# A change to a kernel

A Trainium2 kernel in raw Bass. Each change is traced through the code before it is run; then its result is given, and at the end why.

## The inputs

From the reference program:

~~~python
kernel_name = 'mk_adaln_attn_ffn_d2_seqx_r8_6e4ce1'
~~~

The reference program's inputs, by name, type and shape:

~~~text
x: float32 [8, 256, 128]
cond_1024: float32 [8, 128]
L0_cond_WQ_w: float32 [128, 1024]
L0_cond_WQ_b: float32 [1024]
L0_cond_WK_w: float32 [128, 1024]
L0_cond_WK_b: float32 [1024]
L0_cond_WV_w: float32 [128, 1024]
L0_cond_WV_b: float32 [1024]
L0_cond_WO_w: float32 [1024, 128]
L0_cond_WO_b: float32 [128]
L0_attn_Wqkv: float32 [128, 3072]
L0_attn_Wout: float32 [1024, 128]
L0_attn_bout: float32 [128]
L0_cond2_W_ir: float32 [128, 128]
L0_cond2_W_iz: float32 [128, 128]
L0_cond2_W_in: float32 [128, 128]
L0_cond2_b_ir: float32 [128]
L0_cond2_b_iz: float32 [128]
L0_cond2_b_in: float32 [128]
L0_cond2_W_hr: float32 [128, 128]
L0_cond2_W_hz: float32 [128, 128]
L0_cond2_W_hn: float32 [128, 128]
L0_cond2_b_hn: float32 [128]
L0_ffn_router_w: float32 [8, 128]
L0_ffn_W1: float32 [8, 128, 512]
L0_ffn_b1: float32 [8, 512]
L0_ffn_W2: float32 [8, 512, 128]
L0_ffn_b2: float32 [8, 128]
L1_cond_W: float32 [128, 256]
L1_cond_b: float32 [128]
L1_cond_alpha: float32 [128]
L1_attn_w_q12: float32 [128, 256]
L1_attn_w_k12: float32 [128, 256]
L1_attn_w_v: float32 [128, 128]
L1_attn_lambda_q1: float32 [128]
L1_attn_lambda_k1: float32 [128]
L1_attn_lambda_q2: float32 [128]
L1_attn_lambda_k2: float32 [128]
L1_cond2_weight: float32 [128, 128]
L1_ffn_gate_w: float32 [8, 128]
L1_ffn_wg: float32 [8, 512, 128]
L1_ffn_wu: float32 [8, 512, 128]
L1_ffn_wd: float32 [8, 128, 512]
~~~

## The kernel

This version passes the check below. Parts that the changes do not touch are left out, as marked.

~~~python
from contextlib import ExitStack
import concourse.bass as bass
from concourse import mybir
F32 = mybir.dt.float32
BF16 = mybir.dt.bfloat16
I32 = mybir.dt.int32
ACT = mybir.ActivationFunctionType
ALU = mybir.AluOpType
AX = mybir.AxisListType
P = 128
B, T, D = 8, 256, 128
TOK = B * T
NBLK = TOK // P
HEADS, HD = 16, 64
INNER = HEADS * HD
NC = INNER // P
E = 8
# ... lines 18 to 23 stand in the diff
                      ("lq1", 1), ("lk1", 1), ("lq2", 1), ("lk2", 1), ("b1", E * NF), ("cond", B),
                      ("router", E), ("gate", E), ("b2_0", 1)):
    ROWS[_name] = (_at, _count)
    _at += _count
NROWS = _at
class Net:
    pass
def allocate(nc, ctx):
    n = Net()
    def sb(name, shape, dt=F32):
        return ctx.enter_context(nc.sbuf_tensor(name, shape, dt))
    n.sb = sb
    n.xT = sb("xT", [P, TOK])
    n.cols = sb("cols", [P, P])
# ... lines 38 to 44 stand in the diff
    n.wq12 = sb("wq12", [P, 2 * D])
# ... lines 46 to 52 stand in the diff
    n.load_x = ctx.enter_context(nc.semaphore("load_x"))
    n.load_local = ctx.enter_context(nc.semaphore("load_local"))
    n.load_later = ctx.enter_context(nc.semaphore("load_later"))
# ... lines 56 to 62 stand in the diff
             ("bo", a["L0_cond_WO_b"]), ("bout", a["L0_attn_bout"]),
             ("alpha", a["L1_cond_alpha"]), ("lq1", a["L1_attn_lambda_q1"]), ("lk1", a["L1_attn_lambda_k1"]),
             ("lq2", a["L1_attn_lambda_q2"]), ("lk2", a["L1_attn_lambda_k2"])]
    with ExitStack() as local:
        def sem(name):
            return local.enter_context(nc.semaphore(name))
        rows_done = sem("rows_done"); ident_base = sem("ident_base"); ident_done = sem("ident_done")
        x_turned = sem("x_turned"); x_kept = sem("x_kept")
        rows = local.enter_context(nc.sbuf_tensor("rows", [NROWS, P], F32))
# ... lines 72 to 74 left out
        with nc.Block() as block:
            @block.sync
            def _(sp):
                for name, src in small:
                    r0, k = ROWS[name]
                    sp.dma_start(rows[r0:r0 + k, :], src.rearrange("(r d) -> r d", d=P)).then_inc(n.load_small, 16)
                r0, k = ROWS["b1"]
                sp.dma_start(rows[r0:r0 + k, :], a["L0_ffn_b1"].rearrange("e (c f) -> (e c) f", f=P)).then_inc(n.load_small, 16)
                for name, src in (("cond", "cond_1024"), ("router", "L0_ffn_router_w"), ("gate", "L1_ffn_gate_w")):
                    r0, k = ROWS[name]
                    sp.dma_start(rows[r0:r0 + k, :], a[src]).then_inc(n.load_small, 16)
                r0 = ROWS["b2_0"][0]
                sp.dma_start(rows[r0:r0 + 1, :], a["L0_ffn_b2"][0:1, :]).then_inc(n.load_small, 16)
            @block.scalar
            def _(act):
                act.dma_start(xtok[:, :, :], a["x"].rearrange("b (i p) d -> p (b i) d", p=P)).then_inc(n.load_x, 16)
                for dst, key in ((wk, "L0_cond_WK_w"), (wv, "L0_cond_WV_w"), (wq, "L0_cond_WQ_w")):
                    act.dma_start(dst[:, :], a[key]).then_inc(n.load_local, 16)
# ... lines 93 to 98 left out
                nc.scalar.activation(n.cols[:, 0:NROWS], turn_rows[:, :], ACT.Copy)
            @block.gpsimd
            def _(pool):
                pool.memset(n.ident[:, :], 0.0).then_inc(ident_base, 1)
                pool.wait_ge(ident_base, 1)
                pool.affine_select(out=n.ident[:, :], in_=n.ident[:, :], compare_op=ALU.not_equal, fill=1.0,
                                   base=0, pattern=[[-1, P]], channel_multiplier=1).then_inc(ident_done, 1)
                pool.wait_ge(ident_done, 1)
                pool.tensor_copy(n.identb[:, :], n.ident[:, :])
# ... lines 108 to 113 stand in the diff
                pe.wait_ge(ident_done, 1)
                pe.wait_ge(n.load_x, 16)
                for g in range(NBLK // 4):
                    if g >= 2:
                        pe.wait_ge(x_kept, g - 1)
                    for i in range(4):
                        mm = nc.tensor.transpose(turn[g % 2][:, i, :], xtok[:, 4 * g + i, :], n.ident[:, :])
                    mm.then_inc(x_turned, 1)
                pe.wait_ge(n.load_small, 16 * (len(small) + 5))
                nc.tensor.transpose(turn_rows[:, :], rows[:, :], n.ident[0:NROWS, 0:NROWS]).then_inc(rows_done, 1)
def local_attention(nc, n, a, yB, wq, wk, wv, wo, wqkv, wout):
    J = 3
    GB = 2
    W = GB * T
    NG = B // GB
    STEPS = NG * NC
# ... lines 130 to 133 left out
    SCALE = float(HD) ** -0.5
    with ExitStack() as local:
        def sb(name, shape, dt=F32):
            return local.enter_context(nc.sbuf_tensor(name, shape, dt))
        def ps(name, shape, dt=F32):
            return local.enter_context(nc.psum_tensor(name, shape, dt))
        def sem(name):
            return local.enter_context(nc.semaphore(name))
# ... lines 142 to 165 left out
        pj = [ps(f"pj{i}", [P, W]) for i in range(2)]
        bc = [ps(f"bc{i}", [P, W]) for i in range(2)]
        sc = ps("sc", [P, W])
        y_ps = ps("y_ps", [P, W])
        tok = ps("tok", [P, W])
        tr = ps("tr", [2 * 3 * HR, 2, W], BF16)
# ... lines 172 to 183 left out
        with nc.Block() as block:
            @block.sync
            def _(sp):
                sp.dma_start(wqkv[:, :], a["L0_attn_Wqkv"]).then_inc(n.load_linear, 16)
                sp.dma_start(wout[:, :, :], a["L0_attn_Wout"].rearrange("(c p) d -> p c d", p=P)).then_inc(n.load_linear, 16)
                for i, key in enumerate(("L0_cond2_W_ir", "L0_cond2_W_iz", "L0_cond2_W_in",
# ... lines 190 to 199 stand in the diff
                pool.memset(pick[:, :, :, :, :], 0.0).then_inc(const_a, 1)
                done = 1
                for j in range(J):
                    for part in range(3):
                        pool.wait_ge(const_a, done)
                        pool.affine_select(out=pick[:, j, :, :, :], in_=pick[:, j, :, :, :], compare_op=ALU.not_equal,
                                           fill=1.0, base=-HR * part - 3 * HR * (j % 2), pattern=[[-2, NC], [-1, 2], [0, HD]],
                                           channel_multiplier=1).then_inc(const_a, 1)
                        done += 1
            @block.tensor
            def _(pe):
# ... lines 211 to 216 left out
                def project(s, i):
                    if s >= STEPS:
                        return
                    g, c = divmod(s, NC)
# ... lines 221 to 439 left out
            def _(dve):
# ... lines 441 to 465 left out
                def product(s):
# ... lines 467 to 472 left out
                    three = bass.AP(one.tensor, one.offset, [one.ap[0], (1, J), *one.ap[1:]])
# ... lines 474 to 513 left out
                rows = prob[:, :, :, :].rearrange("p i j e -> p (i j) e")
# ... lines 515 to 523 left out
                def part_last(g):
                    dve.wait_ge(soft, 9 * g + 8)
                    nc.vector.tensor_tensor(rest2[:, :, :], rest1[:, :, :], parts[:, :, 1, :], ALU.subtract).then_inc(soft, 1)
# ... lines 527 to 580 left out
def linear_attention(nc, n, yB, wqkv, wout):
    SEG = T // P
# ... lines 583 to 585 left out
    W = P + 2
    GROUPS = ((0, 1, 2), (3, 4, 5), (6, 7))
    NG = len(GROUPS)
    with ExitStack() as local:
        def sb(name, shape, dt=F32):
            return local.enter_context(nc.sbuf_tensor(name, shape, dt))
        def ps(name, shape):
            return local.enter_context(nc.psum_tensor(name, shape, F32))
        def sem(name):
            return local.enter_context(nc.semaphore(name))
        kk = [sb(f"kk{i}", [P, SEG, INNER]) for i in range(2)]
        vv = [sb(f"vv{i}", [P, SEG, NC, W]) for i in range(2)]
# ... lines 598 to 603 left out
        heads = sb("l_heads", [P, SEG, INNER])
        headsT = sb("l_headsT", [P, NC, T])
        mask = sb("mask", [P, W])
        pj = [ps(f"lpj{i}", [P, 512]) for i in range(2)]
        kv_ps = [ps(f"kv_ps{i}", [P, 3, W]) for i in range(2)]
        att_ps = [ps(f"att_ps{i}", [P, 3, W]) for i in range(2)]
        t_ps = ps("lt_ps", [P, 4, P])
        out_ps = ps("out_ps", [P, T])
# ... lines 612 to 615 left out
        def kind(i):
            if i >= ELU:
                return "v", i - ELU
            return ("k", "q")[i // 2 % 2], 2 * (i // 4) + i % 2
        def elu_target(b, i):
            what, j = kind(i)
# ... lines 622 to 628 stand in the diff
                def project(b, i):
                    if b >= B:
                        return
                    g = PIECES * b + i
                    if g >= 2:
# ... lines 634 to 646 left out
                def key_values(b, j):
# ... lines 648 to 650 left out
                    for k, c in enumerate(GROUPS[j]):
                        for i in range(SEG):
                            mm = nc.tensor.matmul(kv_ps[g % 2][:, k, :], kk[b % 2][:, i, P * c:P * c + P],
                                                  vv[b % 2][:, i, c, :], start=(i == 0), stop=(i == SEG - 1))
                    mm.then_inc(kv_done, 1)
                def attend(b, j):
                    i, grp = divmod(j, NG)
                    g = 2 * NG * b + j
                    pe.wait_ge(kv_kept, NG * b + grp + 1)
# ... lines 660 to 665 left out
                def turn(b, j):
                    i, half = divmod(j, 2)
                    pe.wait_ge(normed, 2 * NG * b + NG * i + (2, 3)[half])
# ... lines 669 to 708 left out
            def _(act):
                act.wait_ge(const, 1)
                def keep(b, i):
# ... lines 712 to 731 left out
                def keep_turned(b, j):
                    i, half = divmod(j, 2)
# ... lines 734 to 754 left out
            def _(dve):
# ... lines 756 to 774 left out
                def keep_key_values(b, j):
# ... lines 776 to 780 left out
                    nc.vector.tensor_tensor(kv[:, c:c + k, :], kv_ps[g % 2][:, 0:k, :],
                                            mask[:, :].unsqueeze(1).broadcast_to([P, k, W]), ALU.mult).then_inc(kv_kept, 1)
                def normalise(b, j):
                    i, grp = divmod(j, NG)
# ... lines 785 to 814 left out
def gru_scan(nc, n, a, hist, w1, w2, diffT, logits):
    G = P // B
    GROUPS = T // G
    JOBS = GROUPS * E
    SEG = T // P
    FILL = 16
    b10, b20, r0 = ROWS["b1"][0], ROWS["b2_0"][0], ROWS["router"][0]
    with ExitStack() as local:
        def sb(name, shape, dt=F32):
            return local.enter_context(nc.sbuf_tensor(name, shape, dt))
        def sem(name):
            return local.enter_context(nc.semaphore(name))
        def ps(name, shape):
            return local.enter_context(nc.psum_tensor(name, shape, F32))
# ... lines 829 to 848 stand in the diff
        choice_kept = sem("g_choice_kept"); bias_in = sem("g_bias_in"); bias_kept = sem("g_bias_kept"); back_in = sem("g_back_in"); kept = sem("g_kept")
        def gate_slot(pre, s):
            return pre[s // G % 2][:, B * (s % G):B * (s % G) + B]
        def n_slot(s):
            return pre_n[s // G % 2][:, 16 * (s % G):16 * (s % G) + 16]
        def second(ap):
            return ap.rearrange("p (b two) -> p two b", two=2)[:, 1]
        def first(ap):
            return ap.rearrange("p (b two) -> p two b", two=2)[:, 0]
        def at_step(s):
# ... lines 859 to 867 stand in the diff
                sp.dma_start(w1[:, :, :], a["L0_ffn_W1"].rearrange("e d f -> d e f")).then_inc(n.load_experts, 16)
                sp.dma_start(w2[:, :, :, :], a["L0_ffn_W2"].rearrange("e (f p) d -> p e f d", p=P)).then_inc(n.load_experts, 16)
            @block.gpsimd
            def _(pool):
                pool.memset(hist[:, 16 * 40:], 0.0).then_inc(hist_zero, 1)
            @block.tensor
            def _(pe):
                pe.wait_ge(n.load_later, n.later_loads)
                pe.wait_ge(const, 4)
                def inputs(g, i):
                    if g >= 2 and i == 0:
                        pe.wait_ge(state, G * (g - 1) + 1)
                    nv = pre_n[g % 2][:, 0:256].rearrange("p (x two) -> p two x", two=2)
                    rv, zv = pre_r[g % 2][:, 0:P], pre_z[g % 2][:, 0:P]
                    out = (rv, zv, nv[:, 1], nv[:, 0], rv, zv, nv[:, 1])[i]
# ... lines 883 to 965 stand in the diff
                act.preload_act_table(ACT.Sigmoid)
                act.wait_ge(const, 4)
# ... lines 968 to 995 stand in the diff
                V.memset(hist[:, 0:16 * 40], 0.0).then_inc(const, 1)
                dve.wait_ge(const, 4)
                V.tensor_copy(second(at_step(0)), n.condT).then_inc(state, 1)
                dve.wait_ge(state, 1)
                def choose(g, k):
                    dve.wait_ge(logits_in, g + 1)
# ... lines 1002 to 1018 stand in the diff
                    dve.wait_ge(y_in, v + 1)
                    if e == 0:
                        if g:
                            dve.wait_ge(back_in, g)
                        V.tensor_copy(y0[:, :], y_ps)
                        dve.wait_ge(choosing, 4 * (g + 1))
                        V.tensor_scalar(diff[:, :], y_ps, choice[:, 0:1], None, ALU.mult).then_inc(summed, 1)
                    else:
                        dve.wait_ge(summed, v)
                        V.scalar_tensor_tensor(diff[:, :], y_ps, choice[:, e:e + 1], diff[:, :],
                                               ALU.mult, ALU.add).then_inc(summed, 1)
# ... lines 1030 to 1075 stand in the diff
    with ExitStack() as local:
        def sb(name, shape, dt=F32):
            return local.enter_context(nc.sbuf_tensor(name, shape, dt))
        def sem(name):
            return local.enter_context(nc.semaphore(name))
        wide = [P, NBLK, E]
        score, prob, mark, chosen = (sb(k, wide) for k in ("r_score", "r_prob", "r_mark", "r_chosen"))
        top, total, best, first = (sb(k, [P, NBLK]) for k in ("r_top", "r_total", "r_best", "r_first"))
# ... lines 1084 to 1088 left out
        iota_m8 = sb("iota_m8", [P, E])
        before = sb("before", [P, P])
# ... lines 1091 to 1096 left out
        rank, kept = sb("r_rank", [P, NBLK]), sb("r_kept", [P, NBLK])
# ... lines 1098 to 1102 left out
        diag_done = sem("r_diag_done"); spread = sem("r_spread"); totals_in = sem("r_totals"); totals_kept = sem("r_totals_kept"); adding = sem("r_adding"); summed = sem("r_summed"); added_in = sem("r_added_in");
        with ExitStack() as early:
            tp = early.enter_context(nc.psum_tensor("tp", [3 * E, TOK], BF16))
            tq = early.enter_context(nc.psum_tensor("tq", [3 * E, TOK], BF16))
            with nc.Block() as block:
                @block.gpsimd
                def _(pool):
                    pool.memset(before[:, :], 1.0).then_inc(const, 1)
                    pool.tensor_scalar(iota_m8[:, :], n.iota8[:, :], -float(E), None, ALU.add).then_inc(const, 1)
                    pool.wait_ge(const, 2)
                    pool.affine_select(out=before[:, :], in_=before[:, :], compare_op=ALU.is_gt, fill=0.0,
                                       base=0, pattern=[[-1, P]], channel_multiplier=1).then_inc(const, 1)
                    pool.memset(ones[:, :], 1.0)
                    pool.memset(zeros[:, :], 0.0)
                @block.scalar
                def _(act):
                    act.preload_act_table(ACT.Exp)
                    act.wait_ge(step, 2)
                    nc.scalar.activation(prob[:, :, :], score[:, :, :], ACT.Exp).then_inc(exp_done, 1)
                    act.wait_ge(turned, 2)
                    nc.scalar.activation(partsT[:, :], tp[:, :], ACT.Copy).then_inc(turned_kept, 1)
                @block.tensor
                def _(pe):
                    for src, dst, ready in ((picks, tq, 6), (parts, tp, 14)):
                        pe.wait_ge(step, ready)
                        for i in range(NBLK):
                            mm = nc.tensor.transpose(dst[:, P * i:P * i + P],
                                                     src[:, i, :, :].rearrange("p k e -> p (k e)"), n.identb[:, :])
                        mm.then_inc(turned, 1)
                @block.vector
                def _(dve):
                    at = [0]
                    def done(ins):
                        at[0] += 1
                        ins.then_inc(step, 1)
# ... lines 1138 to 1161 left out
        PIECE = 1024
        pieces = [(i, c0, min(PIECE, TOK - c0), k) for i in range(NBLK) for k, c0 in enumerate(range(P * i, TOK, PIECE))]
        NP = len(pieces)
        with ExitStack() as middle:
            rows = [middle.enter_context(nc.psum_tensor(f"rows{i}", [P, PIECE], F32)) for i in range(3)]
# ... lines 1167 to 1197 left out
                def _(act):
                    act.wait_ge(totals_in, 1)
                    nc.scalar.activation(cum[0][:, E:], totals[:, 0:(NBLK - 1) * E], ACT.Copy).then_inc(totals_kept, 1)
# ... lines 1201 to 1251 left out
            def _(pe):
                for m in range(4):
                    pe.wait_ge(diag_done, m + 1)
                    nc.tensor.matmul(keptB[m][:, :], ones[:, :], diag[:, 4 * m:4 * m + 4, :].rearrange("p i t -> p (i t)"),
                                     start=True, stop=True).then_inc(spread, 1)
            @block.gpsimd
            def _(pool):
                for m in range(2):
                    pool.wait_ge(added_in, m + 1)
                    x = n.xT[:, :].rearrange("p (t b) -> p t b", b=B)[:, :, 2 * m:2 * m + 2]
                    pool.tensor_tensor(x, added[m][:, :].rearrange("p (t b) -> p t b", b=2), x, ALU.add)
# ... lines 1263 to 1275 left out
def gate_scan(nc, n, a, s2, qk, vt, xt, wb, wgT, wuT, wdT):
    G = 32
# ... lines 1278 to 1284 left out
    SCALE = float(D) ** -0.25
    MOD_EPS = 1e-8
    plan, at = {}, 0
    def put(earliest, items):
        nonlocal at
        at = max(at, earliest)
# ... lines 1291 to 1304 left out
    with ExitStack() as local:
        def sb(name, shape, dt=F32):
            return local.enter_context(nc.sbuf_tensor(name, shape, dt))
        def sem(name):
            return local.enter_context(nc.semaphore(name))
# ... lines 1310 to 1318 left out
        pre = [local.enter_context(nc.psum_tensor(f"s_pre{i}", [P, 512], F32)) for i in range(2)]
# ... lines 1320 to 1322 left out
        spare = local.enter_context(nc.psum_tensor("spare", [P, 512], F32))
# ... lines 1324 to 1332 left out
        def second(ap):
            return ap.rearrange("p (b two) -> p two b", two=2)[:, 1]
        with nc.Block() as block:
            @block.sync
            def _(sp):
                sp.sem_clear(n.early_sems)
                for j, (key, dst, e) in enumerate(jobs):
                    if j >= RAW:
                        sp.wait_ge(jobs_turned, j - RAW + 1)
                    src = a[key][e]
                    src = src.rearrange("(f p) h -> p f h", p=P) if dst is not wdT else src.rearrange("h (f i) -> h f i", i=P)
                    sp.dma_start(raw[j % RAW][:, :, :], src).then_inc(ld[j % RAW], 16)
# ... lines 1345 to 1364 left out
            def _(pe):
# ... lines 1366 to 1379 left out
                for s in range(T):
# ... lines 1381 to 1396 left out
                    if s in plan:
# ... lines 1398 to 1405 left out
                        elif kind == "x":
                            for j in range(2):
                                tokens = n.xT[:, :].rearrange("p (t b) -> p b t", b=B)[:, k, P * j:P * j + P]
# ... lines 1409 to 1418 left out
                        else:
                            for j in range(2):
                                states = s2[:, B:B + B * P].rearrange("p (t b) -> p b t", b=B)[:, 2 * k + j]
# ... lines 1422 to 1427 left out
            def _(act):
# ... lines 1429 to 1432 left out
                for s in range(T):
# ... lines 1434 to 1444 left out
                    if s - 1 in plan:
                        i, kind, p, k = plan[s - 1]
                        act.wait_ge(pj_in, i + 1)
                        scale = 1.0
# ... lines 1449 to 1453 left out
                        elif kind == "w":
                            out, src, scale = wb[:, k, :], pj[i % 2][:, 0:D + E], ys[:, k:k + 1]
                        elif kind == "qk":
                            scale = -SCALE if k < 2 else 1.0
# ... lines 1458 to 1483 left out
def diff_attention(nc, n, s2, qk, vt, xt, wb, mt, mrow):
# ... lines 1485 to 1487 left out
    SEG = T // P
# ... lines 1489 to 1492 left out
    with ExitStack() as local:
        def sb(name, shape, dt=F32):
            return local.enter_context(nc.sbuf_tensor(name, shape, dt))
        def ps(name):
            return local.enter_context(nc.psum_tensor(name, [P, 512], F32))
        def sem(name):
            return local.enter_context(nc.semaphore(name))
# ... lines 1500 to 1505 left out
        diff = [sb(f"diff{i}", [P, T]) for i in range(2)]
        diffT = [sb(f"diffT{i}", [P, SEG, P]) for i in range(2)]
# ... lines 1508 to 1527 left out
        with nc.Block() as block:
# ... lines 1529 to 1543 left out
            def _(pe):
# ... lines 1545 to 1551 left out
                for i, row in enumerate(("lk1", "lk2")):
                    r0 = ROWS[row][0]
                    mm = nc.tensor.matmul(o_ps[0][:, i:i + 1], lq[:, i, :], n.cols[:, r0:r0 + 1], start=True, stop=True)
                mm.then_inc(lam_in, 1)
                def values(k):
# ... lines 1557 to 1561 left out
                    for j in range(2):
                        states = s2[:, B * (P + 1):B * (T + 1)].rearrange("p (t b) -> p b t", b=B)[:, 2 * k + j]
# ... lines 1564 to 1623 left out
            def _(act):
# ... lines 1625 to 1642 left out
                def keep(u):
                    act.wait_ge(t_in, u + 1)
                    if u >= 2:
                        act.wait_ge(o_in, u - 1)
                    nc.scalar.activation(diffT[u % 2][:, :, :], t_ps[u % 2], ACT.Copy).then_inc(t_kept, 1)
# ... lines 1648 to 1662 left out
            def _(dve):
                V = nc.vector
                for i, row in enumerate(("lq1", "lq2")):
                    r0 = ROWS[row][0]
# ... lines 1667 to 1724 left out
            def _(sp):
                for b in range(B):
                    sp.wait_ge(m_kept, b + 1)
                    sp.dma_start(mrow[T * b:T * b + T, :].rearrange("(i p) d -> p i d", p=P),
                                 mt[:, SEG * b:SEG * b + SEG, 0:D]).then_inc(n.m_stored, 16)
def sparse_experts(nc, n, xt, mt, mrow, yrow, wgT, wuT, wdT, out):
# ... lines 1731 to 1739 left out
    with ExitStack() as local:
        def sb(name, shape, dt=F32):
            return local.enter_context(nc.sbuf_tensor(name, shape, dt))
        def ps(name, shape, dt=F32):
            return local.enter_context(nc.psum_tensor(name, shape, dt))
        def sem(name):
            return local.enter_context(nc.semaphore(name))
        y0, y1 = sb("y_top", [P, NBLK, D]), sb("y_next", [P, NBLK, D])
        val, mark, one, two, both = (sb(k, wide) for k in ("m_val", "m_mark", "m_one", "m_two", "m_both"))
        v1, v2, first, gap, p_exp, p_sum, p_top, p_next = (sb(k, [P, NBLK]) for k in (
            "m_v1", "m_v2", "m_first", "m_gap", "m_exp", "m_sum", "m_ptop", "m_pnext"))
        iota_m8 = sb("m_iota", [P, E])
# ... lines 1752 to 1768 left out
        xT = [sb(f"xgT{i}", [P, P]) for i in range(3)]
        gate = [sb(f"x_gate{i}", [P, FF]) for i in range(2)]
        hid = [sb(f"x_hid{i}", [P, FF]) for i in range(2)]
# ... lines 1772 to 1776 left out
        y_ps = bank_a[:, 0, :]
# ... lines 1778 to 2078 left out
            w1 = mid.enter_context(nc.sbuf_tensor("w1", [P, E, FF], F32))
            w2 = mid.enter_context(nc.sbuf_tensor("w2e", [P, E, NF, D], F32))
            hist = mid.enter_context(nc.sbuf_tensor("hist", [P, 16 * (T + P // B)], F32))
# ... lines 2082 to 2106 left out
    for name, value in inputs.items():
# ... lines 2108 to 2113 left out
~~~

## The check

Each version is built for the chip and then run in the instruction-level simulator with its race detector on. The run must end, and the outputs must be finite and agree with the reference within bounds. A version can fail by a data race, a semaphore race, a deadlock, NaN or inf, wrong values, a read of memory that it has not written, or a refusal by the build. The simulator fills memory that was never written with NaN and refuses most reads of bytes that still belong to an earlier tile.

## Change 1, to the kernel above

~~~diff
--- before.py
+++ after.py
@@ -18,6 +18,7 @@
 FF = 512
 NF = FF // P
 CAPACITY = -(-TOK * 5 // (E * 4))
+SPLIT = 32
 ROWS = {}
 _at = 0
 for _name, _count in (("bq", NC), ("bk", NC), ("bv", NC), ("bo", 1), ("bout", 1), ("alpha", 1),
@@ -38,7 +39,9 @@
     n.ident = sb("ident", [P, P])
     n.identb = sb("identb", [P, P], BF16)
     n.gru_w = sb("gru_w", [P, 6, P])
-    n.gru_b = sb("gru_b", [1, 4, P])
+    n.gru_b = sb("gru_b", [2 * SPLIT + 1, 4, P])
+    n.bias_parts = sb("bias_parts", [P, 5, P], BF16)
+    n.ones_b = sb("ones_b", [P, P], BF16)
     n.ones_row = sb("ones_row", [1, P])
     n.b_l1 = sb("b_l1", [1, P])
     n.l1w = sb("l1w", [P, 2 * D])
@@ -46,7 +49,7 @@
     n.wk12 = sb("wk12", [P, 2 * D])
     n.wv1 = sb("wv1", [P, D])
     n.wmod = sb("wmod", [P, D])
-    n.b2 = sb("b2", [E, D])
+    n.b2 = sb("b2", [2 * SPLIT + E, D])
     n.iota8 = sb("iota8", [P, E])
     n.condT = n.cols[:, ROWS["cond"][0]:ROWS["cond"][0] + B]
     n.load_small = ctx.enter_context(nc.semaphore("load_small"))
@@ -56,7 +59,7 @@
     n.load_experts = ctx.enter_context(nc.semaphore("load_experts"))
     n.m_stored = ctx.enter_context(nc.semaphore("m_stored"))
     n.load_linear = ctx.enter_context(nc.semaphore("load_linear"))
-    n.later_loads = 16 * 17
+    n.later_loads = 16 * 27
     return n
 def setup(nc, n, a, wq, wk, wv, wo):
     small = [("bq", a["L0_cond_WQ_b"]), ("bk", a["L0_cond_WK_b"]), ("bv", a["L0_cond_WV_b"]),
@@ -108,6 +111,8 @@
                 for e in range(E):
                     pool.memset(n.iota8[:, e:e + 1], float(e))
                 pool.memset(n.ones_row[:, :], 1.0)
+                pool.memset(n.ones_b[:, :], 1.0)
+                pool.memset(n.bias_parts[:, :, :], 0.0)
                 pool.memset(n.cols[:, NROWS:P], 0.0)
             @block.tensor
             def _(pe):
@@ -190,10 +195,11 @@
                                          "L0_cond2_W_hr", "L0_cond2_W_hz", "L0_cond2_W_hn")):
                     sp.dma_start(n.gru_w[:, i, :], a[key]).then_inc(n.load_later, 16)
                 for i, key in enumerate(("L0_cond2_b_hn", "L0_cond2_b_ir", "L0_cond2_b_iz", "L0_cond2_b_in")):
-                    sp.dma_start(n.gru_b[:, i, :], a[key].rearrange("(r d) -> r d", r=1)).then_inc(n.load_later, 16)
+                    for r in range(0, 3 * SPLIT, SPLIT):
+                        sp.dma_start(n.gru_b[r:r + 1, i, :], a[key].rearrange("(r d) -> r d", r=1)).then_inc(n.load_later, 16)
                 sp.dma_start(n.b_l1[:, :], a["L1_cond_b"].rearrange("(r d) -> r d", r=1)).then_inc(n.load_later, 16)
                 for dst, key in ((n.l1w, "L1_cond_W"), (n.wq12, "L1_attn_w_q12"), (n.wk12, "L1_attn_w_k12"),
-                                 (n.wv1, "L1_attn_w_v"), (n.wmod, "L1_cond2_weight"), (n.b2, "L0_ffn_b2")):
+                                 (n.wv1, "L1_attn_w_v"), (n.wmod, "L1_cond2_weight"), *((n.b2[r:r + E, :], "L0_ffn_b2") for r in range(0, 3 * SPLIT, SPLIT))):
                     sp.dma_start(dst[:, :], a[key]).then_inc(n.load_later, 16)
             @block.gpsimd
             def _(pool):
@@ -622,7 +628,29 @@
             if what == "k":
                 return kk[b % 2][:, j // 2, 512 * (j % 2):512 * (j % 2) + 512]
             return qq[b % 2][:, 2 * j:2 * j + 2, :].rearrange("p c t -> p (c t)")
+        bias_high = sb("bias_high", [2 * SPLIT + E, 4, P], BF16)
+        bias_rest = sb("bias_rest", [2 * SPLIT + E, 4, P])
+        bias_split = sem("bias_split")
         with nc.Block() as block:
+            @block.gpsimd
+            def _(pool):
+                pool.wait_ge(n.load_later, n.later_loads)
+                done = 0
+                for width, count, at in ((1, 4, 0), (E, 1, 4)):
+                    for part in range(3):
+                        rows = slice(SPLIT * part, SPLIT * part + width)
+                        value = n.gru_b[rows, :, :] if at == 0 else n.b2[rows, :].unsqueeze(1)
+                        high, rest = bias_high[rows, 0:count, :], bias_rest[rows, 0:count, :]
+                        for _ in range(part):
+                            pool.tensor_copy(high, value).then_inc(bias_split, 1)
+                            done += 1
+                            pool.wait_ge(bias_split, done)
+                            pool.tensor_tensor(rest, value, high, ALU.subtract).then_inc(bias_split, 1)
+                            done += 1
+                            pool.wait_ge(bias_split, done)
+                            value = rest
+                        pool.tensor_copy(n.bias_parts[rows, at:at + count, :], value).then_inc(bias_split, 1)
+                        done += 1
             @block.tensor
             def _(pe):
                 pe.wait_ge(n.load_linear, 32)
@@ -829,20 +857,19 @@
         pre_r = [ps(f"pre_r{i}", [P, 512]) for i in range(2)]
         pre_z = [ps(f"pre_z{i}", [P, 512]) for i in range(2)]
         pre_n = [ps(f"pre_n{i}", [P, 512]) for i in range(2)]
-        h_ps = ps("gh_ps", [P, NF, P])
-        y_bank = ps("gy_ps", [P, 4, P])
-        y_ps, turn_ps, diff_ps, logits_ps = (y_bank[:, i, :] for i in range(4))
-        rz = [sb(f"rz{i}", [P, 32]) for i in range(2)]
+        h_ps = ps("gh_ps", [P, 4, P])[:, 0:2, :]
+        y_ps = ps("gy_ps", [P, 512])[:, 0:P]
+        reset = [sb(f"reset{i}", [P, 16]) for i in range(2)]
         narg = [sb(f"narg{i}", [P, 16]) for i in range(2)]
-        keepz = [sb(f"keepz{i}", [P, 16]) for i in range(2)]
+        fresh = [sb(f"fresh{i}", [P, 16]) for i in range(2)]
         mix = [sb(f"mix{i}", [P, 16]) for i in range(2)]
         hid = [sb(f"ghid{i}", [P, NF, P]) for i in range(2)]
         diff, y0 = sb("g_diff", [P, D]), sb("g_y0", [P, D])
-        top, mark, first_e, choice = sb("g_top", [P, 1]), sb("g_mark", [P, E]), sb("g_first", [P, 1]), sb("g_choice", [P, E])
-        choiceT = sb("g_choiceT", [E, P])
+        top, mark, first_e, choice = sb("g_top", [P, 1]), sb("g_mark", [P, E]), sb("g_first", [P, 1]), sb("g_choice", [P, P])
+        choiceT = sb("g_choiceT", [P, P], BF16)
         iota_m8, zero_hot = sb("g_iota", [P, E]), sb("g_zero_hot", [P, E])
         const = sem("g_const"); r_pre = sem("r_pre"); z_pre = sem("z_pre"); n_pre = sem("n_pre")
-        r_done = sem("r_done"); z_done = sem("z_done"); narg_done = sem("narg_done"); n_done = sem("n_done"); z_used = sem("z_used")
+        r_done = sem("r_done"); z_done = sem("z_done"); narg_done = sem("narg_done"); n_done = sem("n_done"); mixed = sem("mixed")
         state = sem("state"); hist_zero = sem("hist_zero"); all_logits = sem("all_logits")
         h_in = sem("g_h_in"); h_done = sem("g_h_done"); y_in = sem("g_y_in"); summed = sem("g_summed")
         logits_in = sem("g_logits"); choosing = sem("g_choosing"); choice_in = sem("g_choice_in")
@@ -859,9 +886,11 @@
             return hist[:, 16 * s:16 * s + 16]
         def tokens(g):
             return second(hist[:, 16 * (G * g + 1):16 * (G * (g + 1) + 1)])
-        def jobs_at(s):
-            return divmod(s - G, G)
-        STEPS = T + G + 5
+        def spare(grp, k):
+            at = P * (k + 1)
+            return pre_r[grp % 2][:, at:at + P]
+        HALVES = 2 * JOBS
+        STEPS = T + G + 4
         with nc.Block() as block:
             @block.sync
             def _(sp):
@@ -883,83 +912,79 @@
                     if i < 3:
                         lhsT, rhs = n.gru_w[:, i, :], n.xT[:, P * g:P * g + P]
                     else:
-                        lhsT, rhs = n.gru_b[:, i - 3, :], n.ones_row[:, :]
+                        lhsT, rhs = n.bias_parts[:, i - 3, :], n.ones_b[:, :]
                     nc.tensor.matmul(out, lhsT, rhs, start=(i < 3), stop=False, skip_group_check=True)
-                def hidden(v):
-                    g, e = divmod(v, E)
-                    if v:
-                        pe.wait_ge(h_done, NF * v)
-                    for f in range(NF):
-                        mm = nc.tensor.matmul(h_ps[:, f, :], w1[:, e, P * f:P * f + P], tokens(g), start=True, stop=True)
+                def hidden(u):
+                    v, half = divmod(u, 2)
+                    grp, e = divmod(v, E)
+                    if u == 0:
+                        pe.wait_ge(n.load_experts, 32)
+                    else:
+                        pe.wait_ge(h_done, 2 * u)
+                    for f in (2 * half, 2 * half + 1):
+                        mm = nc.tensor.matmul(h_ps[:, f % 2, :], w1[:, e, P * f:P * f + P], tokens(grp), start=True, stop=True)
                     mm.then_inc(h_in, 1)
-                def output(v):
-                    g, e = divmod(v, E)
-                    pe.wait_ge(h_done, NF * (v + 1))
-                    if v:
+                def output(u):
+                    v, half = divmod(u, 2)
+                    e = v % E
+                    pe.wait_ge(h_done, 2 * (u + 1))
+                    if half == 0 and v:
                         pe.wait_ge(summed, v)
-                    for f in range(NF):
+                    for f in (2 * half, 2 * half + 1):
                         mm = nc.tensor.matmul(y_ps, hid[v % 2][:, f, :], w2[:, e, f, :], start=(f == 0), stop=(f == NF - 1))
-                    mm.then_inc(y_in, 1)
+                    if half:
+                        mm.then_inc(y_in, 1)
                 def work(s):
-                    g, k = jobs_at(s)
-                    if g < 0:
+                    if s < G:
                         for _ in range(FILL):
                             nc.tensor.matmul(y_ps, n.identb[:, :], n.identb[:, :], start=True, stop=True)
                         return
-                    v = (s - G) // 2
-                    if k % 2 == 0 and v < JOBS:
-                        if v == 0:
-                            pe.wait_ge(n.load_experts, 32)
-                        hidden(v)
-                    if s == G + 3:
-                        pe.wait_ge(choosing, 2)
-                    if k % 2 == 1 and 0 <= v - 1 < JOBS:
-                        output(v - 1)
-                    if k == 1 and g < GROUPS:
-                        if g:
-                            pe.wait_ge(bias_kept, g)
-                        nc.tensor.matmul(logits_ps, tokens(g), n.cols[:, :], start=True, stop=True).then_inc(logits_in, 1)
-                    if k == 3 and g:
-                        pe.wait_ge(summed, E * g)
-                        if g < GROUPS:
-                            pe.wait_ge(choosing, 4 * g + 2)
-                        nc.tensor.transpose(diff_ps, diff[:, :], n.ident[:, :])
-                        nc.tensor.transpose(turn_ps, y0[:, :], n.ident[:, :]).then_inc(back_in, 1)
-                    if k == 5 and g < GROUPS:
-                        pe.wait_ge(choosing, 4 * (g + 1))
-                        if g:
-                            pe.wait_ge(kept, 2 * g)
-                        nc.tensor.transpose(turn_ps[0:E, :], choice[:, :], n.ident[:, :]).then_inc(choice_in, 1)
-                    if k == 7 and g < GROUPS:
-                        pe.wait_ge(choice_kept, g + 1)
-                        nc.tensor.matmul(turn_ps, n.b2[:, :], choiceT[:, :], start=True, stop=True).then_inc(bias_in, 1)
+                    grp, k = divmod(s - G, G)
+                    if s - G < HALVES:
+                        hidden(s - G)
+                    if 0 <= s - G - 1 < HALVES:
+                        output(s - G - 1)
+                    if k == 0 and grp < GROUPS:
+                        nc.tensor.matmul(spare(grp, 2)[:, 0:E], tokens(grp), n.cols[:, r0:r0 + E], start=True, stop=True).then_inc(logits_in, 1)
+                    if k == 2 and grp < GROUPS:
+                        pe.wait_ge(choosing, 4 * (grp + 1))
+                        nc.tensor.transpose(spare(grp, 2), choice[:, :], n.ident[:, :]).then_inc(choice_in, 1)
+                    if k == 2 and grp:
+                        pe.wait_ge(summed, E * grp)
+                        nc.tensor.transpose(spare(grp, 1), diff[:, :], n.ident[:, :])
+                        nc.tensor.transpose(spare(grp, 0), y0[:, :], n.ident[:, :]).then_inc(back_in, 1)
+                    if k == 5 and grp < GROUPS:
+                        pe.wait_ge(choice_kept, grp + 1)
+                        pe.wait_ge(kept, 2 * grp)
+                        nc.tensor.matmul(spare(grp, 2), n.bias_parts[:, 4, :], choiceT[:, :], start=True, stop=True).then_inc(bias_in, 1)
                 for i in range(7):
                     inputs(0, i)
                 for s in range(STEPS):
                     if s < T:
                         h = second(hist[:, 16 * s:16 * (s + G)]).rearrange("p (s b) -> p s b", b=B)
-                        at = 16 * (s % G)
                         at8 = B * (s % G)
-                        r_out, z_out = (pre[s // G % 2][:, at8:at8 + P].rearrange("p (s b) -> p s b", b=B) for pre in (pre_r, pre_z))
-                        n_out = first(pre_n[s // G % 2][:, at:at + 16 * G]).rearrange("p (s b) -> p s b", b=B)
+                        z_out = pre_z[s // G % 2][:, at8:at8 + P].rearrange("p (s b) -> p s b", b=B)
+                        now = second(at_step(s))
                         if s == 24:
                             pe.wait_ge(hist_zero, 1)
                         pe.wait_ge(state, s + 1)
-                        for out, i, ready in ((r_out, 3, r_pre), (n_out, 5, n_pre), (z_out, 4, z_pre)):
-                            nc.tensor.matmul(out, n.gru_w[:, i, :], h, start=False, stop=True,
+                        for out, i, rhs, ready in ((gate_slot(pre_r, s), 3, now, r_pre), (first(n_slot(s)), 5, now, n_pre),
+                                                   (z_out, 4, h, z_pre)):
+                            nc.tensor.matmul(out, n.gru_w[:, i, :], rhs, start=False, stop=True,
                                              skip_group_check=True).then_inc(ready, 1)
                     elif s == T:
                         pe.wait_ge(state, T + 1)
+                        for m in range(NBLK):
+                            b, half = divmod(m, SEG)
+                            states = hist[:, 16:16 * (T + 1)].rearrange("p (t b two) -> p two b t", b=B, two=2)[:, 1]
+                            mm = nc.tensor.matmul(pre_r[0][:, E * m:E * m + E], states[:, b, P * half:P * half + P],
+                                                  n.cols[:, r0:r0 + E], start=True, stop=True)
+                        mm.then_inc(all_logits, 1)
                     work(s)
-                    if T < s <= T + NBLK:
-                        b, half = divmod(s - T - 1, SEG)
-                        states = hist[:, 16:16 * (T + 1)].rearrange("p (t b two) -> p two b t", b=B, two=2)[:, 1]
-                        mm = nc.tensor.matmul(pre_r[0][:, E * (s - T - 1):E * (s - T)], states[:, b, P * half:P * half + P],
-                                              n.cols[:, r0:r0 + E], start=True, stop=True)
-                        if s == T + NBLK:
-                            mm.then_inc(all_logits, 1)
                     g, i = s // G + 1, s % G - 9
                     if g < GROUPS and 0 <= i < 7:
+                        if i == 0 and g >= 2:
+                            pe.wait_ge(bias_kept, g - 1)
                         inputs(g, i)
             @block.scalar
             def _(act):
@@ -968,28 +993,30 @@
                 for s in range(STEPS):
                     if s < T:
                         act.wait_ge(r_pre, s + 1)
-                        nc.scalar.activation(second(rz[s % 2][:, 0:16]), gate_slot(pre_r, s), ACT.Sigmoid).then_inc(r_done, 1)
+                        nc.scalar.activation(second(reset[s % 2][:, :]), gate_slot(pre_r, s), ACT.Sigmoid).then_inc(r_done, 1)
                         act.wait_ge(z_pre, s + 1)
-                        nc.scalar.activation(second(rz[s % 2][:, 16:32]), gate_slot(pre_z, s), ACT.Sigmoid).then_inc(z_done, 1)
+                        nc.scalar.activation(second(fresh[s % 2][:, :]), gate_slot(pre_z, s), ACT.Sigmoid, scale=-1.0).then_inc(z_done, 1)
                         act.wait_ge(narg_done, s + 1)
-                        nc.scalar.activation(first(mix[s % 2][:, :]), second(narg[s % 2][:, :]), ACT.Tanh).then_inc(n_done, 1)
-                    v, odd = divmod(s - G, 2)
-                    if odd and 0 <= v < JOBS:
+                        nc.scalar.activation(first(mix[s % 2][:, :]), second(narg[s % 2][:, :]), ACT.Tanh, scale=-1.0).then_inc(n_done, 1)
+                    u = s - G
+                    if 0 <= u < HALVES:
+                        v, half = divmod(u, 2)
                         e = v % E
-                        act.wait_ge(h_in, v + 1)
+                        act.wait_ge(h_in, u + 1)
                         if v >= 2:
                             act.wait_ge(y_in, v - 1)
-                        for f in range(NF):
+                        for f in (2 * half, 2 * half + 1):
                             at = b10 + NF * e + f
-                            nc.scalar.activation(hid[v % 2][:, f, :], h_ps[:, f, :], ACT.Relu,
+                            nc.scalar.activation(hid[v % 2][:, f, :], h_ps[:, f % 2, :], ACT.Relu,
                                                  bias=n.cols[:, at:at + 1]).then_inc(h_done, 1)
             @block.vector
             def _(dve):
                 V = nc.vector
                 for i in range(2):
-                    V.memset(rz[i][:, :], 0.0)
-                    V.memset(keepz[i][:, :], 0.0)
+                    V.memset(reset[i][:, :], 0.0)
+                    V.memset(fresh[i][:, :], 0.0)
                     last = V.memset(mix[i][:, :], 0.0)
+                V.memset(choice[:, :], 0.0)
                 last.then_inc(const, 1)
                 V.tensor_scalar(iota_m8[:, :], n.iota8[:, :], -float(E), None, ALU.add).then_inc(const, 1)
                 V.tensor_scalar(zero_hot[:, :], n.iota8[:, :], 0.0, None, ALU.is_equal).then_inc(const, 1)
@@ -1002,17 +1029,19 @@
                     if g or k:
                         dve.wait_ge(choosing, 4 * g + k)
                     if k == 0:
-                        ins = V.tensor_reduce(top[:, :], logits_ps[:, r0:r0 + E], AX.X, ALU.max)
+                        ins = V.tensor_reduce(top[:, :], spare(g, 2)[:, 0:E], AX.X, ALU.max)
                     elif k == 1:
-                        ins = V.scalar_tensor_tensor(mark[:, :], logits_ps[:, r0:r0 + E], top[:, 0:1], iota_m8[:, :], ALU.is_equal, ALU.mult)
+                        ins = V.scalar_tensor_tensor(mark[:, :], spare(g, 2)[:, 0:E], top[:, 0:1], iota_m8[:, :], ALU.is_equal, ALU.mult)
                     elif k == 2:
                         ins = V.tensor_reduce(first_e[:, :], mark[:, :], AX.X, ALU.min)
                     else:
                         if g:
                             dve.wait_ge(choice_in, g)
                             dve.wait_ge(summed, E * g)
-                        ins = V.scalar_tensor_tensor(choice[:, :], iota_m8[:, :], first_e[:, 0:1], zero_hot[:, :],
-                                                     ALU.is_equal, ALU.subtract)
+                        three = [P, 3, E]
+                        ins = V.scalar_tensor_tensor(choice[:, 0:3 * SPLIT].rearrange("p (k c) -> p k c", c=SPLIT)[:, :, 0:E],
+                                                     iota_m8[:, :].unsqueeze(1).broadcast_to(three), first_e[:, 0:1],
+                                                     zero_hot[:, :].unsqueeze(1).broadcast_to(three), ALU.is_equal, ALU.subtract)
                     ins.then_inc(choosing, 1)
                 def add(v):
                     g, e = divmod(v, E)
@@ -1030,46 +1059,44 @@
                 def keep(g):
                     cols = slice(P * g, P * g + P)
                     dve.wait_ge(back_in, g + 1)
-                    V.scalar_tensor_tensor(n.xT[:, cols], turn_ps, n.cols[:, b20:b20 + 1], n.xT[:, cols],
+                    V.scalar_tensor_tensor(n.xT[:, cols], spare(g + 1, 0), n.cols[:, b20:b20 + 1], n.xT[:, cols],
                                            ALU.add, ALU.add).then_inc(kept, 1)
                     dve.wait_ge(bias_kept, g + 1)
-                    V.tensor_tensor(diffT[:, cols], diff_ps, diffT[:, cols], ALU.add).then_inc(kept, 1)
+                    V.tensor_tensor(diffT[:, cols], spare(g + 1, 1), diffT[:, cols], ALU.add).then_inc(kept, 1)
                 for s in range(STEPS):
                     if s < T:
                         p = s % 2
                         dve.wait_ge(r_done, s + 1)
                         dve.wait_ge(n_pre, s + 1)
-                        V.tensor_tensor_scan(narg[p][:, :], rz[p][:, 0:16], n_slot(s), 0.0,
+                        V.tensor_tensor_scan(narg[p][:, :], reset[p][:, :], n_slot(s), 0.0,
                                              ALU.mult, ALU.add).then_inc(narg_done, 1)
-                        z = second(rz[p][:, 16:32])
                         dve.wait_ge(z_done, s + 1)
-                        V.tensor_scalar(second(keepz[p][:, :]), z, -1.0, 1.0, ALU.mult, ALU.add).then_inc(z_used, 1)
-                        V.tensor_tensor(second(mix[p][:, :]), z, second(at_step(s)), ALU.mult).then_inc(z_used, 1)
-                        dve.wait_ge(z_used, 2 * s + 2)
+                        V.scalar_tensor_tensor(second(mix[p][:, :]), second(fresh[p][:, :]), 1.0, second(at_step(s)),
+                                               ALU.subtract, ALU.mult).then_inc(mixed, 1)
+                        dve.wait_ge(mixed, s + 1)
                         dve.wait_ge(n_done, s + 1)
-                        V.tensor_tensor_scan(at_step(s + 1), keepz[p][:, :], mix[p][:, :], 0.0,
-                                             ALU.mult, ALU.add).then_inc(state, 1)
-                    g, k = jobs_at(s)
-                    if g < 0:
+                        V.tensor_tensor_scan(at_step(s + 1), fresh[p][:, :], mix[p][:, :], 0.0,
+                                             ALU.mult, ALU.subtract).then_inc(state, 1)
+                    if s < G:
                         continue
-                    if k == 4 and g:
-                        keep(g - 1)
-                    if k == 2 and g < GROUPS:
-                        choose(g, 0)
-                        choose(g, 1)
-                    if k == 3 and g < GROUPS:
-                        choose(g, 2)
-                        choose(g, 3)
-                    if k == 6 and g < GROUPS:
-                        dve.wait_ge(choice_in, g + 1)
-                        V.tensor_copy(choiceT[:, :], turn_ps[0:E, :]).then_inc(choice_kept, 1)
-                    if k == 8 and g < GROUPS:
-                        dve.wait_ge(bias_in, g + 1)
-                        V.tensor_copy(diffT[:, P * g:P * g + P], turn_ps).then_inc(bias_kept, 1)
-                    v = (s - G) // 2 - 2
+                    grp, k = divmod(s - G, G)
+                    if k == 3 and grp:
+                        keep(grp - 1)
+                    if k == 4 and grp < GROUPS:
+                        dve.wait_ge(choice_in, grp + 1)
+                        V.tensor_copy(choiceT[:, :], spare(grp, 2)).then_inc(choice_kept, 1)
+                    if k == 5 and grp < GROUPS:
+                        dve.wait_ge(bias_in, grp + 1)
+                        V.tensor_copy(diffT[:, P * grp:P * grp + P], spare(grp, 2)).then_inc(bias_kept, 1)
+                    v = (s - G) // 2 - 1
                     if k % 2 == 0 and 0 <= v < JOBS:
                         add(v)
-                    if s == T + NBLK + 1:
+                    if k == 0 and grp < GROUPS:
+                        choose(grp, 0)
+                    if k == 1 and grp < GROUPS:
+                        for i in range(1, 4):
+                            choose(grp, i)
+                    if s == T + 1:
                         dve.wait_ge(all_logits, 1)
                         V.tensor_copy(logits[:, :, :].rearrange("p i e -> p (i e)"), pre_r[0][:, 0:NBLK * E])
 def route_top1(nc, n, logits, diffT):
~~~

### Trace

1. Hunks in order.
   - `SPLIT = 32` added.
   - `gru_b` becomes [65,4,P] and `b2` [72,D]. `bias_parts` [P,5,P] bf16 and `ones_b` [P,P] bf16 are new.
   - `later_loads` goes from 16\*17 to 16\*27.
   - Setup pool gains two memsets.
   - Local-attention SP triplicates the `gru_b` and `b2` loads.
   - `linear_attention` gains `bias_high`, `bias_rest`, `bias_split` and a gpsimd body.
   - `gru_scan`: PSUM tensors become `h_ps`, `y_ps` and `spare` inside `pre_r`. `rz`/`keepz` become `reset`/`fresh`, `choice` is [P,P], `choiceT` is bf16, `z_used` becomes `mixed`.
   - PE: half jobs, `now` operands, all logits at `s == T`, a `bias_kept` wait.
   - ACT: scale -1 and half jobs.
   - DVE: new choose layout, new mixing, new schedule.

2. Load count. `gru_b` goes from 4 to 12 DMAs and `b2` from 1 to 3, so 17+8+2 = 27. This matches `16 * 27`. The last slices are 64:65 of 65 rows and 64:72 of 72.

3. Pool split, by `bias_split` value. Width 1: part 0 copy (1); part 1 high 2, rest 3, copy 4; part 2 high 5, rest 6, high 7, rest 8, copy 9. Width E: 10, then 11 to 13, then 14 to 18. Can a later high or rest overwrite bytes still being read? `bias_rest[32:40]` at 12 follows `pool.wait_ge(bias_split, 11)`, which needs copy 4 complete. Every RAW has a full-count wait. Loads are covered by `pool.wait_ge(n.load_later, n.later_loads)`. Rows start at 0, 32, 64 and stay in SBUF, legal for GpSimd. The last copy carries an increment that nobody waits on, and its reader is a later Block. Whether lines 669 to 708 already hold a gpsimd body is left out.

4. Bias matmul. `n.bias_parts[:, i - 3, :]` is nonzero on rows 0, 32, 64 only, the rest being `memset(n.bias_parts, 0.0)`. Against ones it sums high+mid+low, about 24 bits. The order hn, ir, iz, in meets outputs nv[:,0], rv, zv, nv[:,1]. Correct.

5. PSUM budget in `gru_scan`: six `pre_*` banks, one `gh_ps` of 2 KiB, one `gy_ps` of 2 KiB: eight banks. `spare(grp,k)` takes columns 128(k+1), the last being 384:512. Fits.

6. Do `spare` matmuls with `start=True` destroy live gate sums? The Trainium skill's PSUM page says such a matmul clears bits over the whole bank. At s = 16(grp+1)+k the gates use `pre_r[(grp+1)%2]`, the spare uses `pre_r[grp%2]`. Trip grp=0, s=16: gates bank 1, spare bank 0, whose last gate was s=15, and `pe.wait_ge(state, 17)` puts ACT's read of it in the past. Trip grp=7, s=128: gates bank 0, spare bank 1. Since r now writes only `gate_slot`, nothing spills into columns 128 and up of the live r bank. Closed for the start of a period.

7. At the end of a period, `inputs(grp+2, 0)` rewrites bank grp%2 at s%16 = 9. The new `pe.wait_ge(bias_kept, g - 1)` with g=grp+2 needs grp+1, incremented by DVE at k=5 after reading `spare(grp, 2)`. The bank is quiet by then.

8. Bank conflicts inside k=0..5. Logits matmul at k=0; DVE reads in choose 0 and 1; PE writes again at k=2 after `choosing >= 4*(grp+1)`. Could DVE read the turned choice while PE writes y0 into the same bank? DVE at k=3 first runs `keep`, waiting for `back_in >= grp`, raised by the last of these transposes; its choice copy is at k=4. PE's bias matmul at k=5 waits for `choice_kept` and `kept >= 2*grp`, so both keep reads and the copy are over. For grp=0 only the choice transpose exists. No overlap of engines on the bank.

9. Tail. At s=256 all logits fill `pre_r[0][:,0:128]`; `state >= 257` covers earlier reads of bank 0, and spare(15) is bank 1. DVE copies at s=257. The next write of bank 0 is spare(16,·) at s=274, after `summed >= 128`, which DVE reaches at s=272. `STEPS` = 276 admits s=275, where `keep(15)` runs. output(255) falls at s=272 and add(127) there too. All 128 jobs finish.

10. Half jobs. hidden(u) waits for `h_done >= 2u`, two increments per u by ACT. output(2v) is at offset 2v+1 and waits for `summed >= v`, from add(v-1) at offset 2v; that waits for `y_in >= v` from output(2v-1), also at offset 2v. ACT rewriting `hid[v%2]` at offset 2v waits for `y_in >= v-1`. The accumulation group in `gy_ps` stays open over a step, but nothing else enters its bank after the FILL matmuls.

11. Deadlock question: DVE add(8grp) at k=2 waits for `back_in >= grp`, PE at k=2. PE before that waits for `choosing` (DVE k=1) and `summed >= 8grp` (DVE k=0). `choose(g,3)` at k=1 waits for `choice_in >= g` (previous group's k=2) and `summed >= 8g`, with add placed before choose. PE k=5 needs DVE k=3 and k=4; DVE k=5 needs PE k=5. No cycle, first group, middle or last.

12. Arithmetic. `fresh` = sigmoid(-x) = 1-z. Mix second = (fresh-1)\*h = -zh; mix first = tanh(-a) = -n. The scan mult/subtract gives 0\*prev+n = n, then (1-z)n+zh. Correct. The scan waits for `mixed >= s+1`, `n_done`, and earlier `z_done`. DVE writes hist slot s+1 which the wide z matmul reads: `z_done` follows `z_pre`, raised by that matmul. The narrow r and n matmuls read only slot s. Future hist slots are zero, with `hist_zero` awaited at s=24, when the range ends at slot 39.

13. `V.memset(choice)` has no increment; is it ordered with the first choice write and PE's read? Three later DVE instructions raise `const`, and DVE waits for `const >= 4`; the Trainium skill states that VectorE is strict FIFO. The write [P,3,8] into strides of 32 stays in columns 0:96. Its transpose puts choices on rows 0:8, 32:40, 64:72 with zeros elsewhere, matching the b2 parts. The values -1, 0, 1 are exact in bf16. `choice` overwrites follow `choice_in >= g` and `summed`; a `choiceT` overwrite follows the previous `bias_in`.

14. SBUF grows little: 1,024 + 2,048 in the linear stage and 1,280 + 256 for long-lived tensors; the total cannot be formed from the printed lines. The semaphore set grows by one, and what `early_sems` holds is left out.

15. Weighing: no fault was found. The riskiest new access is `spare` sharing the `pre_r` banks, closed by bank parity, `kept >= 2*grp` and `pe.wait_ge(bias_kept, g - 1)`. The remaining doubt is the hidden part of `linear_attention` and the group bookkeeping on `pre_r`. The forecast is a pass.

Verdict before the run: it passes the check (chance of passing: 85 in 100).

### Result

The version passed the check. It also gave the right result on a Trainium2 chip.

## Why change 1 passed

A near version failed with a data race:

~~~text
PsumBankConflict: PSUM bank conflict (core 0): DVE READ(pre_r1) and the earlier PE WRITE(pre_r1) both use PSUM bank 1, partitions 0-31, and nothing orders them: the earlier instruction is PE instruction #3256 and engine DVE is only synchronized with PE instructions through #3255.
Prior Instruction I-6965 :  PE Matmult wait:S[g_choosing]>=64 out=[dt.float32@pre_r1_set+384:[[512, 128], [1, 128]]] in=[dt.float32@ident_set:[[128, 128], [1, 128]], dt.float32@g_choice_set:[[128, 128], [1, 128]]] start_tensor_calc=True stop_tensor_calc=True is_transpose=True tile_size=(128, 128) tile_position=(0, 0)  update:S[g_choice_in]++1
[cut]
~~~

From that version to this one:

~~~diff
--- before.py
+++ after.py
@@ -891,5 +891,5 @@
             return pre_r[grp % 2][:, at:at + P]
         HALVES = 2 * JOBS
-        STEPS = T + G + 2
+        STEPS = T + G + 4
         with nc.Block() as block:
             @block.sync
@@ -947,13 +947,11 @@
                     if k == 0 and grp < GROUPS:
                         nc.tensor.matmul(spare(grp, 2)[:, 0:E], tokens(grp), n.cols[:, r0:r0 + E], start=True, stop=True).then_inc(logits_in, 1)
-                    if k == 2 and grp:
-                        pe.wait_ge(summed, E * grp)
-                        if grp < GROUPS:
-                            pe.wait_ge(choosing, 4 * (grp + 1))
-                        nc.tensor.transpose(spare(grp, 1), diff[:, :], n.ident[:, :])
-                        nc.tensor.transpose(spare(grp, 0), y0[:, :], n.ident[:, :]).then_inc(back_in, 1)
                     if k == 2 and grp < GROUPS:
                         pe.wait_ge(choosing, 4 * (grp + 1))
                         nc.tensor.transpose(spare(grp, 2), choice[:, :], n.ident[:, :]).then_inc(choice_in, 1)
+                    if k == 2 and grp:
+                        pe.wait_ge(summed, E * grp)
+                        nc.tensor.transpose(spare(grp, 1), diff[:, :], n.ident[:, :])
+                        nc.tensor.transpose(spare(grp, 0), y0[:, :], n.ident[:, :]).then_inc(back_in, 1)
                     if k == 5 and grp < GROUPS:
                         pe.wait_ge(choice_kept, grp + 1)
~~~

The tightest spot is `k == 2`, where PE writes `spare(grp, 2)`, `spare(grp, 1)` and `spare(grp, 0)`, all in bank `pre_r[grp % 2]`. In step 3 of the same group DVE runs `keep(grp - 1)`, which reads `spare(grp, 0)` after `dve.wait_ge(back_in, g + 1)`.

In this version the choice transpose is issued first, and the y0 transpose, issued last, carries `.then_inc(back_in, 1)`. The Trainium skill's TensorE page says matmuls complete in program order, so `back_in` proves all three writes finished. The next PE write to that bank waits for `choice_kept` and for `pe.wait_ge(kept, 2 * grp)`.

The near version raised `back_in` first and then issued the choice transpose. Its message names that transpose as #3256: wait `g_choosing`>=64, so grp = 15, output at `pre_r1_set+384`, which is `spare(15, 2)`. DVE is synchronized only through #3255, likely the y0 transpose. The DVE read is not printed as an instruction; likely it is the first one in `keep(14)`, of `spare(15, 0)`. For grp up to 14, step 3 of the group has s < T, so DVE first waits for `n_pre >= s + 1`, which PE raises after the choice transpose; for grp = 15 that wait is gone. The columns differ, but the rule, from the message and the PSUM page, is ordering by bank and quadrant. The differing `STEPS` line does not touch this race: with `T + G + 2` the loop ends at s = 273, before the back transposes at s = 274 and `keep(15)` at s = 275. The PSUM page measures such an overlap as a collision error with wrong data; the near version on a chip: not run. The passing version gave the right result on a chip.

The trace in hindsight. The forecast was right. Step 8 decided it: it has DVE's `keep` waiting for `back_in`, "raised by the last of these transposes", and so covering every `k == 2` write to the bank. Step 15 names bank parity, `kept` and `bias_kept` as the closing lines and leaves out this transpose order, the one the near version's message shows to matter. The result settles the doubts of steps 3, 14 and 15: the left-out lines of `linear_attention`, the SBUF total, the content of `early_sems` and the group bookkeeping on `pre_r`. The first three rested on lines not printed or on the builder.

To carry over. When several PE writes share a PSUM bank that DVE reads behind one semaphore, check that the increment sits on the last PE write before that read, even where the columns are disjoint.
